# Reordering the set-up pipeline before the first slot: PSUM homes and waits for the weight, adapter and spectrum transposes

A Trainium2 kernel in raw Bass, reviewed for correctness before it was run.

## The reference

~~~python
import numpy as np
import jax
import jax.numpy as jnp
def _softmax(x, axis=-1):
    return jax.nn.softmax(x, axis=axis)
def _gelu(x):
    return jax.nn.gelu(x, approximate=True)
def _silu(x):
    return jax.nn.silu(x)
def _sigmoid(x):
    return jax.nn.sigmoid(x)
def _layernorm(x, axis=-1, eps=1e-05):
    m = jnp.mean(x, axis=axis, keepdims=True)
    v = jnp.var(x, axis=axis, keepdims=True)
    return (x - m) / jnp.sqrt(v + eps)
def _scatter_add(tgt, idx, src, axis=0):
    return tgt.at[idx].add(src)
def _segment_sum(src, seg, n):
    return jax.ops.segment_sum(src, seg, n)
kernel_name = 'mk_adaln_attn_ffn_d1_seqx_r4_afc515'
def setup_inputs(seed: int=0):
    np.random.seed(seed)
    _w = jnp.asarray
    def _rec_inputs():
        import jax
        import jax.numpy as jnp
        _rk = jax.random.key(seed)
        x = -7.109e-05 + 0.9999 * jax.random.normal(jax.random.fold_in(_rk, 1), (64, 64, 1024), jnp.float32)
        _lenS = 64 - jax.random.randint(jax.random.fold_in(_rk, 7), (64,), 0, max(1, 64 // 4) + 1, jnp.int32)
        _lenS2 = 64 - jax.random.randint(jax.random.fold_in(_rk, 8), (64,), 0, max(1, 64 // 4) + 1, jnp.int32)
        itok_B_4_50 = jax.random.randint(jax.random.fold_in(_rk, 11), (64,), 4, 51, jnp.int32)
        itok_B_0_15 = jax.random.randint(jax.random.fold_in(_rk, 12), (64,), 0, 16, jnp.int32)
        return (x, itok_B_4_50, itok_B_0_15)
    x, itok_B_4_50, itok_B_0_15 = _rec_inputs()
    def _L0_cond_setup():
        import jax, jax.numpy as jnp
        import numpy as np
        RANK = 16
        ALPHA = 16.0
        SCALING = ALPHA / RANK
        key = jax.random.key(seed)
        k1, k2, k3, k4 = jax.random.split(key, 4)
        batch, n_tok, d_in, d_out, n_adapters, rank = (8, 512, 1024, 1024, 64, RANK)
        x = jax.random.normal(k1, (batch, n_tok, d_in), dtype=jnp.float32)
        A = jax.random.normal(k2, (n_adapters, d_out, rank), dtype=jnp.float32) * 0.02
        B = jax.random.normal(k3, (n_adapters, rank, d_in), dtype=jnp.float32)
        adapter_ids = jax.random.randint(k4, (batch,), 0, n_adapters, dtype=jnp.int32)
        return {'x': x, 'A': A, 'B': B, 'adapter_ids': adapter_ids}
    _L0_cond_all = _L0_cond_setup()
    _L0_cond_in = {k: v for k, v in _L0_cond_all.items() if k in ('A', 'B')}
    del _L0_cond_all
    def _L0_attn_setup():
        import jax, jax.numpy as jnp
        import numpy as np
        import math
        FACTOR = 1
        key = jax.random.key(seed)
        x = jax.random.normal(key, (8, 128, 1024), dtype=jnp.float32)
        return {'x': x}
    _L0_attn_all = _L0_attn_setup()
    _L0_attn_in = {k: v for k, v in _L0_attn_all.items() if k in ()}
    del _L0_attn_all
    def _L0_cond2_setup():
        import jax, jax.numpy as jnp
        import numpy as np
        NUM_CONDITIONS = 16
        IN_CH = 64
        OUT_CH = 64
        B = 64
        T = 1024
        key = jax.random.key(seed)
        k_x, k_w, k_c = jax.random.split(key, 3)
        x = jax.random.normal(k_x, (B, IN_CH, T), dtype=jnp.float32)
        bound = float(np.sqrt(6.0 / IN_CH))
        weights = jax.random.uniform(k_w, (NUM_CONDITIONS, IN_CH, OUT_CH), dtype=jnp.float32, minval=-bound, maxval=bound)
        condition = jax.random.randint(k_c, (B,), 0, NUM_CONDITIONS, dtype=jnp.int64)
        return {'x': x, 'weights': weights, 'condition': condition}
    _L0_cond2_all = _L0_cond2_setup()
    _L0_cond2_in = {k: v for k, v in _L0_cond2_all.items() if k in ('weights',)}
    del _L0_cond2_all
    def _L0_ffn_setup():
        import jax, jax.numpy as jnp
        import numpy as np
        D_IN = 1024
        D_OUT = 1024
        RANK = 16
        NUM_EXPERTS = 8
        TOP_K = 2
        SCALING = 32.0 / RANK
        key = jax.random.key(seed)
        ks = jax.random.split(key, 6)
        x = jax.random.normal(ks[0], (4, 512, D_IN), dtype=jnp.float32)
        W_base = jax.random.normal(ks[1], (D_OUT, D_IN), dtype=jnp.float32) * (1.0 / np.sqrt(D_IN))
        b_base = jax.random.normal(ks[2], (D_OUT,), dtype=jnp.float32) * 0.01
        W_router = jax.random.normal(ks[3], (NUM_EXPERTS, D_IN), dtype=jnp.float32) * 0.01
        A_stack = jax.random.uniform(ks[4], (NUM_EXPERTS, RANK, D_IN), dtype=jnp.float32, minval=-1.0, maxval=1.0) * (1.0 / np.sqrt(D_IN))
        B_stack = jax.random.normal(ks[5], (NUM_EXPERTS, D_OUT, RANK), dtype=jnp.float32) * 0.02
        return {'x': x, 'W_base': W_base, 'b_base': b_base, 'W_router': W_router, 'A_stack': A_stack, 'B_stack': B_stack}
    _L0_ffn_all = _L0_ffn_setup()
    _L0_ffn_in = {k: v for k, v in _L0_ffn_all.items() if k in ('W_base', 'b_base', 'W_router', 'A_stack', 'B_stack')}
    del _L0_ffn_all
    return {'x': x, 'itok_B_4_50': itok_B_4_50, 'itok_B_0_15': itok_B_0_15, 'L0_cond_A': _L0_cond_in['A'], 'L0_cond_B': _L0_cond_in['B'], 'L0_cond2_weights': _L0_cond2_in['weights'], 'L0_ffn_W_base': _L0_ffn_in['W_base'], 'L0_ffn_b_base': _L0_ffn_in['b_base'], 'L0_ffn_W_router': _L0_ffn_in['W_router'], 'L0_ffn_A_stack': _L0_ffn_in['A_stack'], 'L0_ffn_B_stack': _L0_ffn_in['B_stack']}
def reference(x, itok_B_4_50, itok_B_0_15, L0_cond_A, L0_cond_B, L0_cond2_weights, L0_ffn_W_base, L0_ffn_b_base, L0_ffn_W_router, L0_ffn_A_stack, L0_ffn_B_stack):
    import jax
    import jax.numpy as jnp
    def _L0_cond_ref(x, A, B, adapter_ids):
        import jax, jax.numpy as jnp
        import numpy as np
        RANK = 16
        ALPHA = 16.0
        SCALING = ALPHA / RANK
        B_req = B[adapter_ids]
        A_req = A[adapter_ids]
        Bx = jnp.einsum('bni,bri->bnr', x, B_req)
        out = jnp.einsum('bnr,bor->bno', Bx, A_req)
        return out * SCALING
    def _L0_attn_ref(x):
        import jax, jax.numpy as jnp
        import numpy as np
        import math
        FACTOR = 1
        B, C, L = x.shape
        xh = x[:, None]
        f = jnp.fft.rfft(xh, axis=-1)
        corr = jnp.fft.irfft(f * jnp.conj(f), n=L, axis=-1)
        top_k = int(FACTOR * math.log(L))
        weights, delay = jax.lax.top_k(corr, top_k)
        tmp_corr = jax.nn.softmax(weights, axis=-1)
        init_index = jnp.arange(L)
        idx = (init_index[None, None, None, None, :] + delay[..., None]) % L
        pattern = jnp.take_along_axis(xh[:, :, :, None, :], idx, axis=-1)
        delays_agg = jnp.sum(pattern * tmp_corr[..., None], axis=-2)
        return delays_agg[:, 0]
    def _L0_cond2_ref(x, weights, condition):
        import jax, jax.numpy as jnp
        import numpy as np
        NUM_CONDITIONS = 16
        IN_CH = 64
        OUT_CH = 64
        B = 64
        T = 1024
        W = weights[condition]
        return jnp.einsum('bct,bcd->bdt', x, W)
    def _L0_ffn_ref(x, W_base, b_base, W_router, A_stack, B_stack):
        import jax, jax.numpy as jnp
        import numpy as np
        D_IN = 1024
        D_OUT = 1024
        RANK = 16
        NUM_EXPERTS = 8
        TOP_K = 2
        SCALING = 32.0 / RANK
        orig_shape = x.shape
        xf = x.reshape(-1, D_IN)
        logits = xf @ W_router.T
        probs = jax.nn.softmax(logits, axis=-1)
        topk_p, topk_i = jax.lax.top_k(probs, TOP_K)
        topk_p = topk_p / jnp.sum(topk_p, axis=-1, keepdims=True)
        combine = jnp.sum(jax.nn.one_hot(topk_i, NUM_EXPERTS, dtype=xf.dtype) * topk_p[..., None], axis=1)
        h = jnp.einsum('nd,erd->ner', xf, A_stack)
        h = h * combine[..., None]
        lora_out = jnp.einsum('ner,eor->no', h, B_stack) * SCALING
        base_out = xf @ W_base.T + b_base
        out = base_out + lora_out
        return out.reshape(orig_shape[:-1] + (D_OUT,))
    x = x + _L0_attn_ref(_L0_cond_ref(x, L0_cond_A, L0_cond_B, itok_B_4_50))
    x = x + _L0_ffn_ref(_L0_cond2_ref(x, L0_cond2_weights, itok_B_0_15), L0_ffn_W_base, L0_ffn_b_base, L0_ffn_W_router, L0_ffn_A_stack, L0_ffn_B_stack)
    return x
_drawn_inputs = setup_inputs
def setup_inputs(seed=0):
    import zlib
    import numpy as np
    out = dict(_drawn_inputs(seed))
    spreads = {}
    factors = {'L0_ffn_b_base': 26.829}
    for name, (base, spread) in spreads.items():
        noise = np.random.default_rng([zlib.crc32(name.encode()), seed]).standard_normal(out[name].shape)
        drawn = base * np.exp(spread * noise) if base else spread * noise
        out[name] = jnp.asarray(drawn.astype(out[name].dtype))
    for name, factor in factors.items():
        out[name] = (out[name] * factor).astype(out[name].dtype)
    return out
~~~

## The kernel before

This version passed the check below.

Parts that the change does not touch are left out, as marked.

~~~python
from contextlib import ExitStack
import concourse.bass as bass
import numpy as np
from concourse import mybir
F32 = mybir.dt.float32
F32R = mybir.dt.float32r
I32 = mybir.dt.int32
U32 = mybir.dt.uint32
ALU = mybir.AluOpType
ACT = mybir.ActivationFunctionType
P = 128
NS, C, L = 64, 64, 1024
R = 16
E = 8
NT = NS * C // P
SPT = P // C
GS = P // R
NG = NS // GS
TPG = NT // NG
KC = L // P
Q = L // 4
H = L // 2
TR = SPT * R
STK = 3 * TR
HW = E * R + E
NCE = Q + 2
LAG = 2
U = 4
RB = 3
NSEL = 5
LORA_SCALE = 2.0
TALL = P + 1 + E
SMALL = TALL + P + STK
DCOLS = 2 * NCE + 6 * Q + NCE
KCOLS = 5 * Q
def constants():
# ... lines 37 to 75 left out
    small[:TR, TALL + P:] = np.tile(np.eye(TR), 3)
    return {"dft": dft.astype(np.float32), "back": back.astype(np.float32),
            "small": small.astype(np.float32)}
def build(nc, x, attn_ids, mix_ids, ad_a, ad_b, mix_w, w_base, b_base, w_router, a_stack, b_stack,
          dft, back, small, out):
    with ExitStack() as ctx:
        def sb(name, shape, dt=F32):
            return ctx.enter_context(nc.sbuf_tensor(name, shape, dt))
        y2_d = [nc.dram_tensor(f"y2_d{u}", (P * 2 * L, 1), F32, kind="Internal").ap() for u in range(U)]
# ... lines 85 to 101 left out
def wait_apart(eng, regs, holds, *waits):
# ... lines 103 to 108 left out
    for n, (sem, value) in enumerate(waits):
        eng.wait_ge(sem, regs[n] if regs else value)
def tiles(nc, v):
    x, out, y2_d = v["x"], v["out"], v["y2_d"]
# ... lines 113 to 116 left out
    with ExitStack() as ctx:
        def sb(name, shape, dt=F32):
            return ctx.enter_context(nc.sbuf_tensor(name, shape, dt))
        def ps(name, cols):
            return ctx.enter_context(nc.psum_tensor(name, [P, cols], F32))
        def sem(name):
            return ctx.enter_context(nc.semaphore(name))
# ... lines 124 to 259 left out
        TOPS, RS, FS = 14, 9, 6
        SUMS = NSEL + 1
        holds = (cleared, 1)
        a_st, r_st = row[3], row[1]
        b_st = row[2][:, :].rearrange("p (e j r) -> p e j r", e=E, j=KC)
        def slots(eng, slot):
            for s in range(U):
# ... lines 267 to 272 left out
        def has_attn(s):
            return not isinstance(s, int) or s < NT
        def has(t):
            return not isinstance(t, int) or 0 <= t < NT
        def from_first(t):
            return not isinstance(t, int) or t > 0
        def has_group(g):
            return not isinstance(g, int) or g < NG
        def before(u, i, n):
            return ((u - n) % U, i + (u - n) // U)
        def adapter_loads(u, i):
            return (i * (U // 2) + u // 2 + 1) * 48
        def load_w(eng, m):
            if m >= RB:
                eng.wait_ge(w_ps, m - RB + 1)
            eng.dma_start(rolled[m % RB][:, :], v["w_base"].rearrange("(m p) i -> m p i", p=P)[m]
                          ).then_inc(w_in[m % RB], 16)
        def w_at(m):
            return t_ps if m in (0, 2) else o_ps
        def first(s):
            return isinstance(s, int) and s == 0
        @blk.sync
        def _(sp):
            regs = [sp.alloc_register(f"sp_wait{n}") for n in range(3)]
            x_t = x.rearrange("(t b) c l -> t (b c) l", b=SPT)
            out_t = out.rearrange("(t b) c l -> t (b c) l", b=SPT)
            a_src = v["ad_a"].rearrange("n (p j) r -> n p (j r)", p=P)
            a_dst = r1[:, :].rearrange("p (s f) -> p s f", s=GS)
            def sample_id(n, most):
                return sp.value_load(ids[0:1, bass.ds(n, 1)], min_val=0, max_val=most)
            def load_a(g):
                for s in range(GS):
                    n = sample_id(g * GS + s, NS - 1)
                    if s == 0 and from_first(g):
                        wait_apart(sp, regs, holds, (g_h, 2 * g), (g_lo_at, g), (f1, 3 * g))
                    sp.dma_start(a_dst[:, s, :], a_src[bass.ds(n, 1)].rearrange("o p f -> (o p) f")
                                 ).then_inc(a_in, 16)
            def load_b(g, dst=b_raw):
                for s in range(GS):
                    n = sample_id(g * GS + s, NS - 1)
                    if s == 0 and from_first(g):
                        sp.wait_ge(ft_ps, g + 1)
                    sp.dma_start(dst[s * R:(s + 1) * R, :],
                                 v["ad_b"][bass.ds(n, 1)].rearrange("o r l -> (o r) l")).then_inc(b_in, 16)
            def load_row(t, u, i):
                if not isinstance(t, int) or t >= U:
                    sp.wait_ge(out_saved[u], i * 16)
                elif t == 1:
                    sp.wait_ge(st_ps, 2)
                elif t == 2:
                    sp.wait_ge(bt_ps, 1)
                sp.dma_start(row[u][:, :], x_t[bass.ds(t, 1)].rearrange("o p l -> (o p) l")
                             ).then_inc(row_in[u], 16)
            def load_adapter(t, u, i):
                if u == 0:
                    wait_apart(sp, regs, holds, (g_h, 2 * i + 2), (g_lo_at, i + 1), (g_lo_sp, i + 1))
                if not isinstance(t, int) or t >= 2:
                    sp.wait_ge(y_mm, t - 1)
                k = u % 2
                for n, src in enumerate((g_hi, g_lo, g_hi)):
                    sp.dma_start(adapter[k][n * TR:(n + 1) * TR, :].bitcast(F32),
                                 src[u * TR:(u + 1) * TR, :, :].bitcast(F32).rearrange("p a l -> p (a l)")
# ... lines 335 to 341 left out
            def slot(s, u, i):
# ... lines 343 to 357 left out
                if has(t):
                    ut, it = before(u, i, LAG)
                    sp.wait_ge(out_add, t + 1)
                    sp.dma_start(out_t[bass.ds(t, 1)].rearrange("o p l -> (o p) l"), row[ut][:, :]
                                 ).then_inc(out_saved[ut], 16)
            sp.dma_start(ids[0:1, 0:NS], v["attn_ids"].rearrange("(o n) -> o n", o=1)).then_inc(ids_in, 16)
# ... lines 364 to 367 left out
            sp.wait_ge(bst_side, 1)
            load_b(0, row[2])
            for m in range(RB, KC - 2):
                load_w(sp, m)
# ... lines 372 to 380 left out
        @blk.tensor
        def _(pe):
            def three(dst, pairs, start, stop):
                n, last = 0, None
                todo = [(a, b) for (ah, al), (bh, bl) in pairs for a, b in ((ah, bh), (ah, bl), (al, bh))]
                for a, b in todo:
                    last = pe.matmul(dst, a, b, start=start and n == 0, stop=stop and n == len(todo) - 1)
                    n += 1
                return last
            def transposed(dst, chunks):
                for n, src in enumerate(chunks):
                    last = pe.transpose(dst[:, n * P:(n + 1) * P], src, ident)
                return last
            def a_transposed(g):
                pe.wait_ge(a_side, g + 1)
                transposed(x_ps, [a_perm[:, j, :] for j in range(KC)]).then_inc(at_ps, 1)
            def fold_transposed(g):
                pe.wait_ge(f2, 5 * g + 5)
                if not from_first(g):
                    pe.wait_ge(bt_out, 1)
                transposed(x_ps, [fold2[:, j // 2, (j % 2) * P:(j % 2 + 1) * P] for j in range(KC)]
                           ).then_inc(ft_ps, 1)
            def a_spectrum(g, odd):
                if not odd:
                    pe.wait_ge(ft_out, g + 1)
                def mm(dst, c, at0, width, start=False, stop=False):
                    return pe.matmul(dst, ft[:, c, :], dft_m[:, at0:at0 + width], start=start, stop=stop,
                                     skip_group_check=True)
                ev, od = x_ps[:, 0:512], x_ps[:, 512:1024]
                sines = 2 * NCE
                if not odd:
                    mm(ev[:, 0:NCE], 0, 0, NCE, start=True)
                    mm(ev[:, 0:NCE], 1, NCE, NCE)
                    mm(ev[:, 0:NCE], 4, DCOLS - NCE, NCE)
                    mm(ev[:, Q:2 * Q], 4, sines, Q)
                    mm(ev[:, Q:2 * Q], 5, sines + Q, Q, stop=True)
                    return
                mm(od[:, 0:Q], 2, sines + 2 * Q, Q, start=True)
                mm(od[:, 0:Q], 3, sines + 3 * Q, Q)
                mm(od[:, Q:2 * Q], 6, sines + 4 * Q, Q)
                mm(od[:, Q:2 * Q], 7, sines + 5 * Q, Q, stop=True).then_inc(sp_ps, 1)
            def b_transposed(g, src=b_raw):
                pe.wait_ge(b_in, (g + 1) * 16 * GS)
                transposed(x_ps, [src[:, j * P:(j + 1) * P] for j in range(KC)]).then_inc(bt_ps, 1)
            def x_transposed(s, u, i, half):
                if half == 0:
                    pe.wait_ge(row_in[u], (i + 1) * 16)
                    if from_first(s):
                        pe.wait_ge(y_free, s)
                for c in range(4 * half, 4 * half + 4):
                    last = pe.transpose(t_ps[:, c * P:(c + 1) * P], row[u][:, c * P:(c + 1) * P], ident)
                last.then_inc(xt_ps, 1)
            def b_times_x(s, u, i):
                if u == 0:
                    pe.wait_ge(bt_out, i + 1)
                if from_first(s):
                    pe.wait_ge(top_step, TOPS * (s - 1) + 2)
                for c in range(KC):
                    if c % 4 == 0:
                        pe.wait_ge(xt_out, 2 * s + 1 + c // 4)
                    last = pe.matmul(bx_ps, bt[:, c, u * TR:(u + 1) * TR], xt[:, c, :],
                                     start=c == 0, stop=c == KC - 1)
                last.then_inc(bx_mm, 1)
            def bx_repeated(s):
                pe.wait_ge(bx_out, s + 1)
                pe.matmul(s_ps, repeat, bx, start=True, stop=True).then_inc(s_mm, 1)
            def spectrum(s, u, i):
                pe.wait_ge(adapter_in[u % 2], adapter_loads(u, i))
                pe.wait_ge(s_lo, s + 1)
                pe.wait_ge(xt_out, 2 * s + 2)
                for c in range(KC):
                    last = pe.matmul(t_ps[:, c * P:(c + 1) * P], adapter[u % 2][:, L + c * P:L + (c + 1) * P],
                                     s_t[:, :], start=True, stop=True)
                last.then_inc(spec_mm, 1)
            def adapter_out(s, u):
                pe.wait_ge(sq_out, s + 1)
                for h in range(2):
                    last = pe.matmul(t_ps[:, h * 512:(h + 1) * 512], s_t[:, :],
                                     adapter[u % 2][:, h * 512:(h + 1) * 512], start=True, stop=True)
                last.then_inc(y_mm, 1)
            def correlation(s):
# ... lines 462 to 466 left out
                three(c_ps[:, Q:2 * Q], [pair(0), pair(1)], True, False)
                pe.matmul(c_ps[:, Q:2 * Q], eo_hi[:, 4, :], back_hi[:, 4, :], start=False, stop=False)
                pe.matmul(c_ps[:, Q:2 * Q], eo_lo[:, 4, :], back_hi[:, 4, :], start=False, stop=True
                          ).then_inc(corr_mm, 1)
            def mixed(t, u, i):
                pe.wait_ge(mix_in[u], (i + 1) * 32)
                pe.wait_ge(sum_step, SUMS * t + SUMS)
                for c in range(KC):
                    last = pe.matmul(x_ps[:, c * P:(c + 1) * P], row[u][:, c * P:(c + 1) * P], mix[u][:, :],
                                     start=True, stop=True)
                    if c % 4 == 3:
                        last.then_inc(x2_mm, 1)
            def project(t):
                if from_first(t):
                    pe.wait_ge(ht_l, t)
                for c in range(KC):
# ... lines 483 to 489 left out
            def base(t, c):
                if c % 4 == 0:
                    pe.wait_ge(x2_l, 2 * t + 1 + c // 4)
                if c == 0 and from_first(t):
                    pe.wait_ge(out_add, t)
                for h in range(2):
                    cols = slice(h * 512, (h + 1) * 512)
                    three(o_ps[:, cols], [((x2_hi[:, c, :], x2_lo[:, c, :]),
                                           (wt_hi[:, c, cols], wt_lo[:, c, cols]))], c == 0, False)
            def experts(t):
                pe.wait_ge(ht_l, t + 1)
                for h in range(2):
                    cols = slice(h * 512, (h + 1) * 512)
                    last = three(o_ps[:, cols], [((ht_hi[:, :], ht_lo[:, :]), (bs_hi[:, cols], bs_lo[:, cols]))],
                                 False, True)
                last.then_inc(out_mm, 1)
            def w_transposed(m):
                pe.wait_ge(w_in[m % RB], 16 * (m // RB + 1))
                if m < 2:
                    pe.wait_ge(*((st_out, 1), (bs_l, 1))[m])
                else:
                    pe.wait_ge(w_l, m - 1 if m < 4 else m)
                transposed(w_at(m), [rolled[m % RB][:, j * P:(j + 1) * P] for j in range(KC)]).then_inc(w_ps, 1)
            def slot(s, u, i):
                t, g = s - LAG, i + 1
                attn, ffn, prep = has_attn(s), has(t), has_group(g)
                if ffn:
                    project(t)
                for c in range(KC):
                    if ffn:
                        base(t, c)
                    if c < 2 and attn and not first(s):
                        x_transposed(s, u, i, c)
                    if c == 2 and attn and not first(s):
                        b_times_x(s, u, i)
                    if c == 2 and u in (0, 2) and prep and ffn:
                        pe.wait_ge(x2_l, 2 * t + 2)
                    if c == (6 if first(s) else 2) and u == 0 and prep:
                        a_transposed(g)
                    if c == 3 and ffn:
                        h_transposed(t)
                    if c == 3 and attn and not first(s):
                        bx_repeated(s)
                    if c == 3 and u == 2 and prep:
                        a_spectrum(g, False)
                    if c == 4 and attn:
                        spectrum(s, u, i)
                    if c == 4 and u == 2 and prep:
                        a_spectrum(g, True)
                    if c == 4 and u == 3 and prep:
                        b_transposed(g)
                    if c == 6 and u == 1 and prep:
                        fold_transposed(g)
                    if c == 5 and attn:
                        adapter_out(s, u)
                    if first(s) and c in (4, 5):
                        w_transposed(KC - 6 + c)
                if ffn:
                    experts(t)
                if has(s - 1):
                    if prep and u == 0:
                        pe.wait_ge(at_out, 2 * g + 2)
                    if prep and u == 1:
                        pe.wait_ge(ft_out, g + 1)
# ... lines 554 to 556 left out
                    if prep and u == 3:
                        pe.wait_ge(bt_out, g + 1)
                    mixed(s - 1, *before(u, i, 1))
                if attn:
                    correlation(s)
            pe.wait_ge(small_in, 32)
            pe.wait_ge(st_in, 48)
            for k in range(KC):
                at0 = (k // 3) * 512 + (k % 3) * HW
                dst = t_ps[:, at0:at0 + HW] if k < 6 else c_ps[:, (k - 6) * HW:(k - 5) * HW]
                pe.transpose(dst[:, 0:P], a_st[:, k * P:(k + 1) * P], ident)
                last = pe.transpose(dst[:, P:HW], r_st[0:E, k * P:(k + 1) * P], ident[0:E, 0:E])
            last.then_inc(st_ps, 1)
            pe.wait_ge(bst_side, 1)
            transposed(o_ps, [a_perm[:, j, :] for j in range(KC)]).then_inc(st_ps, 1)
            w_transposed(0)
            a_transposed(0)
            w_transposed(1)
            w_transposed(2)
            pe.wait_ge(at_out, 2)
            b_transposed(0, row[2])
            w_transposed(3)
            fold_transposed(0)
            pe.wait_ge(w_l, 3)
            x_transposed(0, 0, 0, 0)
            x_transposed(0, 0, 0, 1)
            w_transposed(4)
            b_times_x(0, 0, 0)
            pe.wait_ge(dft_in, 16)
            a_spectrum(0, False)
            a_spectrum(0, True)
            bx_repeated(0)
            w_transposed(5)
            pe.wait_ge(g_h, 2)
            pe.wait_ge(g_lo_sp, 1)
            slots(pe, slot)
        @blk.scalar
        def _(act):
            def copy(dst, src):
                return act.activation(dst, src, ACT.Copy)
            def flat(ap, rule):
                return ap.rearrange(rule)
            def side_by_side(src):
                return copy(a_perm.rearrange("p j (s r) -> p j s r", s=GS), src.rearrange("p s j r -> p j s r"))
            def a_beside(g):
                act.wait_ge(a_in, (g + 1) * 16 * GS)
                if from_first(g):
                    act.wait_ge(f2, 5 * g)
                else:
                    act.wait_ge(st_ps, 2)
                side_by_side(a_raw).then_inc(a_side, 1)
            def a_out(g):
                act.wait_ge(at_ps, g + 1)
                act.wait_ge(a_side, g + 1)
                for b in range(2):
                    copy(at[:, :].rearrange("q (p j) -> q j p", j=KC)[:, 4 * b:4 * b + 4, :],
                         x_ps[:, b * 512:(b + 1) * 512].rearrange("q (j p) -> q j p", j=4)).then_inc(at_out, 1)
            def fold_out(g):
                act.wait_ge(ft_ps, g + 1)
                copy(ft[:, :, :].rearrange("p k c -> p (k c)"), x_ps[:, :]).then_inc(ft_out, 1)
            def a_high(g, u, i):
                act.wait_ge(at_out, 2 * g + 2)
                if from_first(g):
                    act.wait_ge(adapter_in[(u + 1) % 2], adapter_loads(u + 1, i))
                copy(g_hi[:, 0, :], at[:, :]).then_inc(g_h, 1)
            def spectrum_high(g):
                act.wait_ge(sp_ps, g + 1)
                copy(g_hi[:, 1, :], x_ps[:, :]).then_inc(g_h, 1)
            def b_out(g):
                act.wait_ge(bt_ps, g + 1)
                copy(bt[:, :, :].rearrange("p k c -> p (k c)"), x_ps[:, :]).then_inc(bt_out, 1)
            def w_high(m):
                act.wait_ge(w_ps, m + 1)
                copy(wt_hi[:, :, m * P:(m + 1) * P],
                     w_at(m)[:, :].rearrange("p (k o) -> p k o", k=KC)).then_inc(w_h, 1)
            def x_out(s, t):
                for h in range(2):
                    act.wait_ge(xt_ps, 2 * s + 1 + h)
                    if h == 0 and has(t):
                        act.wait_ge(h_mm, t + 1)
                    elif h == 0 and isinstance(s, int) and s == 1:
                        act.wait_ge(fold_step, FS)
                    act.activation(xt[:, 4 * h:4 * h + 4, :].rearrange("p k c -> p (k c)"),
                                   t_ps[:, h * 512:(h + 1) * 512], ACT.Copy).then_inc(xt_out, 1)
            def stack_high(s):
                act.wait_ge(s_mm, s + 1)
                if from_first(s):
                    act.wait_ge(y_mm, s)
                act.activation(s_t[:, :], s_ps, ACT.Copy).then_inc(s_hi, 1)
            def slot(s, u, i):
                t, last, g = s - LAG, s - 1, i + 1
                attn, prep = has_attn(s), has_group(g)
                if has(last):
                    act.wait_ge(top_step, TOPS * last + TOPS)
                    if from_first(last):
                        act.wait_ge(w_step, 2 * last)
                    act.activation(ex[:, :], val[:, 0:NSEL + 1], ACT.Exp, bias=neg_max[:, :],
                                   accum_out=ex_sum[:, :]).then_inc(exp_out, 1)
                if has(t):
                    act.wait_ge(r_step, RS * t + 3)
                    act.activation(rex[:, :], rval[:, 0:2], ACT.Exp, bias=rneg[:, :],
                                   accum_out=rsum[:, :]).then_inc(rexp_out, 1)
                if attn and not first(s):
                    x_out(s, t)
                if prep and u == 0 and not first(s):
                    a_out(g)
                if has(t):
                    act.wait_ge(ht_mm, t + 1)
                    if from_first(t):
                        act.wait_ge(out_mm, t)
                    act.activation(ht_hi[:, :], ht_ps, ACT.Copy).then_inc(ht_h, 1)
# ... lines 668 to 671 left out
                if attn:
                    act.wait_ge(spec_mm, s + 1)
                    act.activation(turn[:, :], t_ps[:, :], ACT.Square).then_inc(sq_out, 1)
                if first(s):
                    w_high(KC - 2)
# ... lines 677 to 680 left out
                if attn:
                    act.wait_ge(y_mm, s + 1)
                    if from_first(s):
                        act.wait_ge(sum_step, SUMS * (s - 1) + 1)
                        act.wait_ge(y_saved, 32 * s)
                    act.activation(y[:, :], t_ps[:, :], ACT.Copy).then_inc(y_out, 1)
                    act.wait_ge(y_out, s + 1)
                    act.activation(t_ps[:, :], y[:, :], ACT.Square, accum_out=corr0[u % 2][:, :]).then_inc(y_free, 1)
                    act.wait_ge(fold_step, FS * s + FS)
                    if from_first(s):
# ... lines 691 to 700 left out
                if has(last):
                    for h in range(2):
                        act.wait_ge(x2_mm, 2 * last + 1 + h)
                        act.activation(x2[:, 4 * h:4 * h + 4, :].rearrange("p k r -> p (k r)"),
                                       x_ps[:, h * 512:(h + 1) * 512], ACT.Copy).then_inc(x2_f, 1)
                        act.activation(x2_hi[:, 4 * h:4 * h + 4, :].rearrange("p k r -> p (k r)"),
                                       x_ps[:, h * 512:(h + 1) * 512], ACT.Copy).then_inc(x2_h, 1)
                if u == 3 and has_group(g + 1):
                    a_beside(g + 1)
            act.dma_start(v["const"][:, 0:TALL], v["small"][:, 0:TALL]).then_inc(small_in, 16)
            act.dma_start(row[2][:, :].rearrange("p (e f) -> p e f", e=E),
                          v["b_stack"].rearrange("e (p j) r -> p e (j r)", p=P)).then_inc(st_in, 16)
            act.dma_start(a_st[:, :], v["a_stack"].rearrange("e r d -> (e r) d")).then_inc(st_in, 16)
# ... lines 714 to 719 left out
                load_w(act, m)
            act.wait_ge(st_ps, 1)
            copy(aw[:, 0:3, :], t_ps[:, 0:3 * HW].rearrange("p (k c) -> p k c", k=3))
            copy(aw[:, 3:6, :], t_ps[:, 512:512 + 3 * HW].rearrange("p (k c) -> p k c", k=3)).then_inc(st_out, 1)
            copy(aw[:, 6:8, :], c_ps[:, 0:2 * HW].rearrange("p (k c) -> p k c", k=2)).then_inc(st_out, 1)
            act.wait_ge(st_ps, 2)
            copy(bs_hi[:, :].rearrange("q (p j) -> q j p", j=KC),
                 o_ps[:, :].rearrange("q (j p) -> q j p", j=KC)).then_inc(st_out, 1)
            a_beside(0)
            act.dma_start(dft_m[:, :], v["dft"]).then_inc(dft_in, 16)
            act.dma_start(y[:, :], v["back"][:, 0:4 * Q]).then_inc(back_in, 16)
            act.dma_start(turn[:, 0:Q], v["back"][:, 4 * Q:5 * Q]).then_inc(back_in, 16)
            act.dma_start(bias[:, :], v["b_base"].rearrange("(o n) -> o n", o=1).broadcast_to([P, L])
                          ).then_inc(bias_in, 16)
            w_high(0)
            a_out(0)
            w_high(1)
            w_high(2)
            b_out(0)
            w_high(3)
            act.wait_ge(back_in, 32)
            copy(back_hi[:, 0:4, :].rearrange("p a c -> p (a c)"), y[:, :]).then_inc(back_h, 1)
            copy(back_hi[:, 4, :], turn[:, 0:Q]).then_inc(back_h, 1)
            fold_out(0)
            act.wait_ge(back_h, 2)
            x_out(0, -LAG)
            w_high(4)
            a_high(0, 3, -1)
            spectrum_high(0)
            stack_high(0)
            w_high(5)
            slots(act, slot)
        @blk.vector
        def _(dve):
            regs = [dve.alloc_register(f"dve_wait{n}") for n in range(2)]
            def low(dst, src, hi):
                return dve.tensor_tensor(dst, src, hi.bitcast(F32), ALU.subtract)
            def top_delays(s, k):
                n = [TOPS * s]
                def step(ins, wait=True):
                    ins.then_inc(top_step, 1)
                    n[0] = n[0] + 1
                    if wait:
                        dve.wait_ge(top_step, n[0])
                corr = c_ps[:, :]
                wait_apart(dve, regs, holds, (corr_mm, s + 1), *([(exp_out, s)] if from_first(s) else []))
                step(dve.max(val[:, :], corr), False)
                wait_apart(dve, regs, holds, (top_step, n[0]))
                step(dve.max_index(idx[:, :], val[:, :], corr))
                step(dve.tensor_scalar(in_even[:, :], idx[:, 0:3], float(Q), 1.0 - H, ALU.is_ge, ALU.mult))
                step(dve.scalar_tensor_tensor(delay[:, 0:3], idx[:, 0:3], 2.0, in_even[:, :], ALU.mult, ALU.add))
                step(dve.tensor_scalar(is_mid[:, :], idx[:, 0:2], float(H - 1), None, ALU.is_equal), False)
                step(dve.tensor_scalar(not_mid[:, :], idx[:, 0:2], float(H - 1), None, ALU.not_equal), False)
                step(dve.tensor_scalar(mirror[:, :], delay[:, 0:3], -1.0, float(L - 2), ALU.mult, ALU.add))
                step(dve.tensor_tensor(part[:, :], mirror[:, 0:2], not_mid[:, :], ALU.mult))
                step(dve.scalar_tensor_tensor(delay[:, 3:5], is_mid[:, :], mirror[:, 2:3], part[:, :],
                                              ALU.mult, ALU.add))
                step(dve.tensor_scalar(off[:, :], delay[:, :], rowbase, None, ALU.add), False)
                step(dve.tensor_tensor(part[:, :], val[:, 0:2], not_mid[:, :], ALU.mult))
                dve.wait_ge(y_free, s + 1)
                step(dve.tensor_scalar(neg_max[:, :], val[:, 0:1], corr0[k][:, :], -1.0, ALU.max, ALU.mult), False)
                step(dve.scalar_tensor_tensor(val[:, 3:5], is_mid[:, :], val[:, 2:3], part[:, :],
                                              ALU.mult, ALU.add), False)
                step(dve.tensor_copy(val[:, 5:6], corr0[k][:, :]), False)
            def weights(s):
                dve.wait_ge(exp_out, s + 1)
                dve.reciprocal(ex_inv[:, :], ex_sum[:, :]).then_inc(w_step, 1)
                dve.wait_ge(w_step, 2 * s + 1)
                if from_first(s):
                    dve.wait_ge(sum_step, SUMS * s)
                dve.tensor_scalar(weight[:, :], ex[:, :], ex_inv[:, :], None, ALU.mult).then_inc(w_step, 1)
# ... lines 791 to 800 left out
            def router(t):
                n = [RS * t]
                def step(ins, wait=True):
                    ins.then_inc(r_step, 1)
                    n[0] = n[0] + 1
                    if wait:
                        dve.wait_ge(r_step, n[0])
                wait_apart(dve, regs, holds, (h_mm, t + 1), *([(hc_out, t)] if from_first(t) else []))
                step(dve.max(rval[:, :], h_ps[:, P:HW]), False)
                wait_apart(dve, regs, holds, (r_step, n[0]))
# ... lines 811 to 827 left out
            def stack_low(s):
                dve.wait_ge(s_hi, s + 1)
                low(s_t[2 * TR:STK, :], s_ps[2 * TR:STK, :], s_t[2 * TR:STK, :]).then_inc(s_lo, 1)
            def spectrum_low(g):
                dve.wait_ge(g_h, 2 * g + 2)
                low(g_lo[:, 1, :], x_ps[:, :], g_hi[:, 1, :]).then_inc(g_lo_sp, 1)
            def w_low(m):
                dve.wait_ge(w_h, m + 1)
                low(wt_lo[:, :, m * P:(m + 1) * P],
                    w_at(m)[:, :].rearrange("p (k o) -> p k o", k=KC),
                    wt_hi[:, :, m * P:(m + 1) * P]).then_inc(w_l, 1)
            def slot(s, u, i):
                t, last, g = s - LAG, s - 1, i + 1
# ... lines 841 to 845 left out
                if has(last):
                    weights(last)
                    add_y(last, ul)
                if has_attn(s) and not first(s):
                    bx_masked(s)
                if has(last):
                    add_rolled(last, ul, 0)
                if has(t):
                    dve.wait_ge(ht_h, t + 1)
                    low(ht_lo[:, :], ht_ps, ht_hi[:, :]).then_inc(ht_l, 1)
                if has_attn(s) and not first(s):
                    stack_low(s)
                if first(s):
                    w_low(KC - 2)
                    w_low(KC - 1)
                if has(last):
                    for n in range(1, NSEL):
                        if n == 2 and u == 2 and has_group(g):
                            spectrum_low(g)
                        add_rolled(last, ul, n)
                if has_attn(s):
                    dve.wait_ge(eo_h, s + 1)
                    low(eo_lo[:, :, :].rearrange("p a r -> p (a r)"), eo[:, :, :].rearrange("p a r -> p (a r)"),
                        eo_hi[:, :, :].rearrange("p a r -> p (a r)")).then_inc(eo_l, 1)
                if has(t):
                    ut = (u - LAG) % U
                    dve.wait_ge(out_mm, t + 1)
                    dve.wait_ge(biased, t + 1)
                    dve.tensor_tensor(row[ut][:, :], o_ps[:, :], row[ut][:, :], ALU.add).then_inc(out_add, 1)
                if has(last):
                    for h in range(2):
                        dve.wait_ge(x2_h, 2 * last + 1 + h)
                        low(x2_lo[:, 4 * h:4 * h + 4, :].rearrange("p k r -> p (k r)"),
                            x_ps[:, h * 512:(h + 1) * 512],
                            x2_hi[:, 4 * h:4 * h + 4, :].rearrange("p k r -> p (k r)")).then_inc(x2_l, 1)
            dve.wait_ge(st_out, 3)
            low(bs_lo[:, :].rearrange("q (p j) -> q j p", j=KC), o_ps[:, :].rearrange("q (j p) -> q j p", j=KC),
                bs_hi[:, :].rearrange("q (p j) -> q j p", j=KC)).then_inc(bs_l, 1)
            for m in range(4):
                w_low(m)
            dve.wait_ge(back_h, 1)
            low(back_lo[:, :, :].rearrange("p a c -> p (a c)"), y[:, :],
                back_hi[:, 0:4, :].rearrange("p a c -> p (a c)")).then_inc(back_l, 1)
            w_low(4)
            bx_masked(0)
            spectrum_low(0)
            stack_low(0)
            w_low(5)
            slots(dve, slot)
        @blk.gpsimd
        def _(pool):
            regs = [pool.alloc_register(f"pool_wait{n}") for n in range(3)]
            for u in range(U):
                pool.memset(mix[u][:, :], 0.0)
            pool.memset(eo[:, 4, :], 0.0).then_inc(cleared, 1)
            def folds(g):
                pool.wait_ge(at_out, 2 * g + 2)
                fwd, rev = at[:, 1:H], at[:, L - 1:H:-1]
                pool.tensor_tensor(fold1[:, 0, 1:H], fwd, rev, ALU.add).then_inc(f1, 1)
                pool.tensor_tensor(fold1[:, 1, 1:H], fwd, rev, ALU.subtract).then_inc(f1, 1)
                pool.tensor_copy(fold1[:, 0, 0:H + 1:H], at[:, 0:H + 1:H]).then_inc(f1, 1)
                wait_apart(pool, regs, holds, (f1, 3 * g + 3), *([(bt_ps, g)] if from_first(g) else []))
                s, d = fold1[:, 0, :], fold1[:, 1, :]
                pool.tensor_tensor(fold2[:, 0, :], s[:, 0:Q], s[:, H:Q:-1], ALU.add).then_inc(f2, 1)
# ... lines 910 to 917 left out
            def bias_added(t, u):
                pool.wait_ge(x2_mm, 2 * t + 2)
                pool.tensor_tensor(row[u][:, :], row[u][:, :], bias[:, :], ALU.add).then_inc(biased, 1)
            def gather(s, u):
                wait_apart(pool, regs, holds, (top_step, TOPS * s + 10), (y_saved, 32 * (s + 1)),
                           *([(sum_step, SUMS * s)] if from_first(s) else []))
                for n in range(NSEL):
                    if n >= RB:
# ... lines 926 to 929 left out
            def powers(s):
                n = [FS * s]
                def step(ins, wait=True):
                    ins.then_inc(fold_step, 1)
                    n[0] = n[0] + 1
# ... lines 935 to 965 left out
_INS = ["x", "itok_B_4_50", "itok_B_0_15", "L0_cond_A", "L0_cond_B", "L0_cond2_weights", "L0_ffn_W_base",
        "L0_ffn_b_base", "L0_ffn_W_router", "L0_ffn_A_stack", "L0_ffn_B_stack"]
def kernel(**inputs):
# ... lines 969 to 973 left out
    args = [nc.dram_tensor(name, a.shape, mybir.dt.from_np(a.dtype), kind="ExternalInput").ap()
            for name, a in arrays.items()]
    args.append(nc.dram_tensor("out", (NS, C, L), F32, kind="ExternalOutput").ap())
# ... lines 977 to 979 left out
~~~

## The change

The set-up before the slot loop shares three two-bank PSUM tensors between the base-weight transposes, the adapter transposes, the folded spectrum and the first row. This version moves the first B-adapter transpose from x_ps to o_ps and weight block 3 from o_ps to t_ps, so the A-adapter chain (transpose, fold, spectrum) runs through x_ps without sharing it with B. The high and low splits on the scalar and vector engines are reordered to match, and each weight block names its own wait in a table. The arithmetic stays the same; only set-up stalls should shrink.

~~~diff
--- before.py
+++ after.py
@@ -287,9 +287,9 @@
                 eng.wait_ge(w_ps, m - RB + 1)
             eng.dma_start(rolled[m % RB][:, :], v["w_base"].rearrange("(m p) i -> m p i", p=P)[m]
                           ).then_inc(w_in[m % RB], 16)
         def w_at(m):
-            return t_ps if m in (0, 2) else o_ps
+            return t_ps if m in (0, 2, 3) else o_ps
         def first(s):
             return isinstance(s, int) and s == 0
         @blk.sync
         def _(sp):
@@ -395,10 +395,8 @@
                 pe.wait_ge(a_side, g + 1)
                 transposed(x_ps, [a_perm[:, j, :] for j in range(KC)]).then_inc(at_ps, 1)
             def fold_transposed(g):
                 pe.wait_ge(f2, 5 * g + 5)
-                if not from_first(g):
-                    pe.wait_ge(bt_out, 1)
                 transposed(x_ps, [fold2[:, j // 2, (j % 2) * P:(j % 2 + 1) * P] for j in range(KC)]
                            ).then_inc(ft_ps, 1)
             def a_spectrum(g, odd):
                 if not odd:
@@ -418,11 +416,11 @@
                 mm(od[:, 0:Q], 2, sines + 2 * Q, Q, start=True)
                 mm(od[:, 0:Q], 3, sines + 3 * Q, Q)
                 mm(od[:, Q:2 * Q], 6, sines + 4 * Q, Q)
                 mm(od[:, Q:2 * Q], 7, sines + 5 * Q, Q, stop=True).then_inc(sp_ps, 1)
-            def b_transposed(g, src=b_raw):
+            def b_transposed(g, src=b_raw, dst=x_ps):
                 pe.wait_ge(b_in, (g + 1) * 16 * GS)
-                transposed(x_ps, [src[:, j * P:(j + 1) * P] for j in range(KC)]).then_inc(bt_ps, 1)
+                transposed(dst, [src[:, j * P:(j + 1) * P] for j in range(KC)]).then_inc(bt_ps, 1)
             def x_transposed(s, u, i, half):
                 if half == 0:
                     pe.wait_ge(row_in[u], (i + 1) * 16)
                     if from_first(s):
@@ -504,12 +502,10 @@
                                  False, True)
                 last.then_inc(out_mm, 1)
             def w_transposed(m):
                 pe.wait_ge(w_in[m % RB], 16 * (m // RB + 1))
-                if m < 2:
-                    pe.wait_ge(*((st_out, 1), (bs_l, 1))[m])
-                else:
-                    pe.wait_ge(w_l, m - 1 if m < 4 else m)
+                pe.wait_ge(*((st_out, 1), (bs_l, 1), (w_l, 1), (w_l, 3), (bt_out, 1), (w_l, 5), (w_l, 6),
+                             (w_l, 7))[m])
                 transposed(w_at(m), [rolled[m % RB][:, j * P:(j + 1) * P] for j in range(KC)]).then_inc(w_ps, 1)
             def slot(s, u, i):
                 t, g = s - LAG, i + 1
                 attn, ffn, prep = has_attn(s), has(t), has_group(g)
@@ -572,22 +568,22 @@
             w_transposed(0)
             a_transposed(0)
             w_transposed(1)
             w_transposed(2)
-            pe.wait_ge(at_out, 2)
-            b_transposed(0, row[2])
+            fold_transposed(0)
+            pe.wait_ge(w_l, 2)
+            b_transposed(0, row[2], o_ps)
             w_transposed(3)
-            fold_transposed(0)
-            pe.wait_ge(w_l, 3)
+            pe.wait_ge(dft_in, 16)
+            a_spectrum(0, False)
+            a_spectrum(0, True)
+            pe.wait_ge(w_l, 4)
             x_transposed(0, 0, 0, 0)
             x_transposed(0, 0, 0, 1)
             w_transposed(4)
             b_times_x(0, 0, 0)
-            pe.wait_ge(dft_in, 16)
-            a_spectrum(0, False)
-            a_spectrum(0, True)
+            w_transposed(5)
             bx_repeated(0)
-            w_transposed(5)
             pe.wait_ge(g_h, 2)
             pe.wait_ge(g_lo_sp, 1)
             slots(pe, slot)
         @blk.scalar
@@ -621,11 +617,11 @@
                 copy(g_hi[:, 0, :], at[:, :]).then_inc(g_h, 1)
             def spectrum_high(g):
                 act.wait_ge(sp_ps, g + 1)
                 copy(g_hi[:, 1, :], x_ps[:, :]).then_inc(g_h, 1)
-            def b_out(g):
+            def b_out(g, src=x_ps):
                 act.wait_ge(bt_ps, g + 1)
-                copy(bt[:, :, :].rearrange("p k c -> p (k c)"), x_ps[:, :]).then_inc(bt_out, 1)
+                copy(bt[:, :, :].rearrange("p k c -> p (k c)"), src[:, :]).then_inc(bt_out, 1)
             def w_high(m):
                 act.wait_ge(w_ps, m + 1)
                 copy(wt_hi[:, :, m * P:(m + 1) * P],
                      w_at(m)[:, :].rearrange("p (k o) -> p k o", k=KC)).then_inc(w_h, 1)
@@ -734,19 +730,19 @@
             w_high(0)
             a_out(0)
             w_high(1)
             w_high(2)
-            b_out(0)
-            w_high(3)
+            a_high(0, 3, -1)
             act.wait_ge(back_in, 32)
             copy(back_hi[:, 0:4, :].rearrange("p a c -> p (a c)"), y[:, :]).then_inc(back_h, 1)
             copy(back_hi[:, 4, :], turn[:, 0:Q]).then_inc(back_h, 1)
             fold_out(0)
+            b_out(0, o_ps)
+            w_high(3)
             act.wait_ge(back_h, 2)
             x_out(0, -LAG)
+            spectrum_high(0)
             w_high(4)
-            a_high(0, 3, -1)
-            spectrum_high(0)
             stack_high(0)
             w_high(5)
             slots(act, slot)
         @blk.vector
@@ -880,16 +876,17 @@
                             x2_hi[:, 4 * h:4 * h + 4, :].rearrange("p k r -> p (k r)")).then_inc(x2_l, 1)
             dve.wait_ge(st_out, 3)
             low(bs_lo[:, :].rearrange("q (p j) -> q j p", j=KC), o_ps[:, :].rearrange("q (j p) -> q j p", j=KC),
                 bs_hi[:, :].rearrange("q (p j) -> q j p", j=KC)).then_inc(bs_l, 1)
-            for m in range(4):
+            for m in range(3):
                 w_low(m)
             dve.wait_ge(back_h, 1)
             low(back_lo[:, :, :].rearrange("p a c -> p (a c)"), y[:, :],
                 back_hi[:, 0:4, :].rearrange("p a c -> p (a c)")).then_inc(back_l, 1)
+            w_low(3)
+            spectrum_low(0)
             w_low(4)
             bx_masked(0)
-            spectrum_low(0)
             stack_low(0)
             w_low(5)
             slots(dve, slot)
         @blk.gpsimd
~~~

## The check

The check is the build for the chip, then a run in the instruction-level simulator with its race detector on. The run must end, and the outputs must be finite and agree with the reference within bounds. The ways it can end:

A. it passes
B. a data race: two accesses to the same memory (SBUF, PSUM or DRAM) that nothing orders, a PSUM bank conflict among them
C. a semaphore race: a wait that different increments can meet, or an increment or clear that is not ordered with a wait and can change what the wait sees
D. deadlock or hang: instructions wait on each other for ever, whether the build finds the cycle, the simulator stops, or the run times out
E. NaN or inf turns up in an output or on the way
F. wrong values: finite, but they differ from the reference by more than the check allows
G. a read of memory that was never written or still holds another tile's data, or an access out of bounds
H. the build refuses the kernel: no space, an operand or instruction that the hardware rules do not allow, or a check of the builder such as low-precision accumulation
I. the chip stops the program with an error

## The review, before the run

The change touches only the prologue, apart from one removed wait that applied to group 0 alone. The main risks are PSUM reuse and a wait cycle among PE, ACT, DVE, Pool and SP.

**x_ps.**
- `a_transposed(0)` writes it, and `a_out(0)` reads it, raising at_out to 2.
- `fold_transposed(0)` now has only `pe.wait_ge(f2, 5 * g + 5)`. Pool's `folds` begins with `pool.wait_ge(at_out, 2 * g + 2)`, so f2 = 5 implies both ACT reads are done. The explicit at_out wait is redundant.
- The old bt_out wait protected x_ps from the B transpose, which no longer uses it.
- `a_spectrum(0, False)` waits ft_out 1.
- The next writers are in the slots, after `pe.wait_ge(g_h, 2)` and `pe.wait_ge(g_lo_sp, 1)`. These cover the ACT and DVE reads.

**o_ps.**
- The b_stack transpose is released by bs_l 1, then block 1 is written.
- `w_low(1)` gives w_l 2. It follows `w_high(1)` through w_h 2, so `pe.wait_ge(w_l, 2)` before `b_transposed(0, row[2], o_ps)` covers both readers.
- `b_out(0, o_ps)` reads the right tensor and raises bt_out; table entry 4 is `(bt_out, 1)`.
- Blocks 5, 6 and 7 wait w_l 5, 6 and 7, each meaning the previous block was split.

**t_ps.**
- Block 0 waits st_out 1, block 2 waits w_l 1, and block 3 waits w_l 3 (block 2 split).
- The first row's transposes wait `pe.wait_ge(w_l, 4)` (block 3 split).
- `w_at` feeds PE, ACT and DVE alike, so all three agree on block 3.
- `spectrum(0)` later waits xt_out 2.

**Bank conflicts.** `w_low` and `spectrum_low` start only after the matching high copy. While ACT runs `b_out` on o_ps, DVE is on t_ps or SBUF. While DVE runs `spectrum_low` on x_ps, ACT has moved to o_ps. No pair shares a bank.

**Deadlock walk.**
- PE order: w0, a, w1, w2, fold, b, w3, spectrum, x, w4, b·x, w5, repeat.
- ACT order: w0, a_out, w1, w2, a_high, back, fold_out, b_out, w3, x_out, spectrum_high, w4, stack, w5.
- DVE order: bs, w0–w2, back, w3, spectrum_low, w4, bx, stack_low, w5.
- PE fold needs f2 5, which needs a_out; ACT has passed it. PE b needs w_l 2, which needs w_h 2. PE w3 needs w_l 3; `w_high(2)` is before `fold_out`.
- PE spectrum needs ft_out 1, given before ACT blocks on bt_ps, and PE has already issued b.
- PE x needs w_l 4. DVE reaches `w_low(3)` after back_h 1, which ACT raised before `w_high(3)`.
- `spectrum_low(0)` needs g_h 2, after x_out; PE reached x with only w_l 4.
- PE w5 needs w_l 5. `w_low(4)` comes before `bx_masked(0)` on DVE, and `w_high(4)` before `stack_high(0)` on ACT. No cycle.

**SP.** `load_w` 3, 4 and 5 wait w_ps 1, 2 and 3, reached by w2. `load_row(2)` waits bt_ps 1, which needs f2, w_l 2 and b_in. Adapter loads wait g_h 2, g_lo_at 1 and g_lo_sp 1, whose prerequisites are a subset of the old ones.

**Counts.** Each of these semaphores keeps its total and single producer: w_ps, w_h and w_l 8 each, g_h 2, bt_ps 1, bt_out 1 before the loop. `a_high` still precedes `spectrum_high`, so Pool and DVE see the same meaning of g_h 1 and 2.

**SBUF.** `a_high(0)` waits at_out 2 before reading at, and at is not reloaded until `load_a(1)` sees g_h 2, g_lo_at 1 and f1 3. y holds its part of the back matrix until slot 0, and turn holds its part until `x_out(0, -LAG)`, which follows `act.wait_ge(back_h, 2)`. ACT's write of y is behind s_lo 1, and `stack_low(0)` follows the back_lo subtraction on DVE. row[2] is reloaded after bt_ps 1.

**Numerics and shapes.** o_ps and x_ps are both 1024 fp32 columns. Transposes and copies are unchanged.

**Least trusted.** The earlier `a_high(0, 3, -1)`: the declarations of g_hi and g_lo are not shown, so an alias with a set-up buffer cannot be excluded by a line. The steady-state waits show none.

Chances: A 90%, B 4%, C 1%, D 2%, E 0.5%, F 1%, G 0.5%, H 0.5%, I 0.5%.

Forecast: A.

## The result

The version passed the check.

## Which parts matter

Each of these was run through the same check:

- the change without its part at lines 508 to 580 (from `if m < 2:`) of the kernel before: failed with a data race ("PsumBankConflict: PSUM bank conflict (core 0): PE WRITE(t_ps) and the earlier Activation READ(t_ps) both use PSUM bank 0, partitions 0-31, and nothing orders them: the earlier instruction is Activation instruction #23 and engine PE is only synchronized with Activation instructions through #22. Two engines may not access one 2048-byte PSUM bank within the same 32-partition quadrant at the same time, reads included and whether or not their bytes overlap (here partitions 0-127 on Activation and 0-127 on PE): the bank is one single-ported RAM per partition a")

## Why

The set-up passes because each reuse of the three shared PSUM tensors has a wait that covers both readers of the previous contents. Those readers are ACT's copy and, where there is one, DVE's subtraction.

**t_ps, the place the run decides.** `return t_ps if m in (0, 2, 3) else o_ps` puts block 3 directly over block 2. The table entry for block 3 is `(w_l, 3)`. DVE's `w_low(2)` raises w_l to 3, and it begins with `dve.wait_ge(w_h, m + 1)`, so it follows ACT's `w_high(2)`. Both readers are finished before PE writes.

The old rule, `pe.wait_ge(w_l, m - 1 if m < 4 else m)`, gives w_l 2 for m = 3. That covers block 1, which lies in o_ps. It was right only while block 3 also went to o_ps.

With the part at lines 508 to 580 left out, the old rule meets the new `w_at`. The tool reports PE's write of t_ps against an ACT read of t_ps, with PE synchronized through #22 only and the read at #23. This fits `w_transposed(3)` against `w_high(2)`: w_l 2 orders PE behind `w_high(1)`, and `w_high(2)` is ACT's next copy. The message does not name the call, and ACT lines before it are left out, so this match is a reading.

The first row then overwrites block 3, so its wait grows to `pe.wait_ge(w_l, 4)`. Keeping w_l 3 would leave the reads of block 3 unordered with the row's transposes. Leaving the part out also restored that older wait, but the reported conflict need not concern it.

**o_ps.** `pe.wait_ge(w_l, 2)` stands before `b_transposed(0, row[2], o_ps)` and covers both reads of block 1. Block 4 follows B, and its entry is `(bt_out, 1)`. That suffices because `b_out(0, o_ps)` is B's only PSUM reader. Waiting only on w_l 4 would not order block 4 after `b_out` by way of DVE alone. It would hold because ACT runs `b_out(0, o_ps)` before `w_high(3)`, so the chosen entry is the direct form of the same order (not run).

**x_ps.** With B gone, only the A chain uses it here. `fold_transposed(0)` waits f2 5. Pool's `folds` starts with `pool.wait_ge(at_out, 2 * g + 2)`, so both ACT copies of the A transpose are complete. `a_spectrum(0, False)` waits ft_out 1. Before the slots, `pe.wait_ge(g_h, 2)` and `pe.wait_ge(g_lo_sp, 1)` cover the readers of the spectrum.

**No cycle.** On ACT, `w_high(3)` stands before `x_out(0, -LAG)`. On PE, `pe.wait_ge(w_l, 4)` stands before `x_transposed(0, 0, 0, 0)`. On DVE, `w_low(3)` stands before `spectrum_low(0)`. PE thus waits for work that neither engine has placed behind the row. Had DVE placed `spectrum_low(0)` ahead of `w_low(3)`, DVE would wait for g_h 2, ACT's `spectrum_high(0)` would stand behind `x_out`, `x_out` would wait for PE's row transposes, and PE would wait for w_l 4 from DVE (not run).

**Not settled.** One run removed the table and the PE reordering up to the row's wait together, so it does not test each wait separately. The removal of the bt_out wait, the ACT and DVE reorderings and any time saved have no run of their own.

## On a chip

By the Trainium skill's PSUM page, two engines on one bank and quadrant at the same time raise PSUM_COLLISION and can corrupt data without stalling, so on the chip the order rests on these semaphore waits and on each engine's own program order; the simulator's race detector accepted them. The spectrum's later column groups, which do not set start, rely on the first matmul clearing the whole bank's written bits, which the same page reports as measured on trn2. Nothing shown gives a run of this kernel on a chip or its speed.

## The review in hindsight

The forecast was right. The deciding step was to pair each new tenant of a tensor with the split of the old one: "block 3 waits w_l 3 (block 2 split)". The run with that wait reverted, together with part of the PE order, failed on t_ps, which supports the step.

There are two weak points. The review gave its least trust to a possible alias of g_hi or g_lo in the earlier `a_high(0, 3, -1)`, while the place shown to carry the change was the pairing of `w_at` with the wait table. It noted that entry in one clause and did not say that the old formula would have given w_l 2, which stops short of block 2.

The sentence "No pair shares a bank" also went further than its argument, which compared ACT and DVE on the three large tensors only and did not place s_ps or bx_ps. Their declarations are left out, and the pass closes that point for the simulator.

## What to carry to other kernels

When a transfer moves to another PSUM tensor, recompute its wait from the last accesses other engines make to the new tensor, because a wait that was correct for the old home may count the wrong block. Include every engine that reads or writes the old contents, and check that the awaited semaphore comes after all of them. Then recheck the next user of that tensor, whose predecessor has changed too. The PSUM page counts any accesses by two engines to the same bank and quadrant at the same time as a collision, two reads included, and disjoint columns do not help.
